# A change to a kernel

A Trainium2 kernel in raw Bass. Each change is traced through the code before it is run; then its result is given, and at the end why.

## The inputs

From the reference program:

~~~python
kernel_name = 'mk_adj_resnorm_d1_adj_256_2992c4'
_drawn_inputs = setup_inputs
def setup_inputs(seed: int = 0):
    np.random.seed(seed)
    _w = jnp.asarray
    def _rec_inputs():
        import jax
        import jax.numpy as jnp
        _gk = jax.random.key(seed)
        x = -0.000929 + 1 * jax.random.normal(jax.random.fold_in(_gk, 1), (8192, 256), jnp.float32)
        _a = jax.random.bernoulli(jax.random.fold_in(_gk, 2), 0.000976562, (8192, 8192))
        _a = jnp.logical_or(_a, jnp.swapaxes(_a, -1, -2))
        _a = jnp.logical_or(_a, jnp.eye(8192, dtype=bool))
        adj = _a.astype(jnp.int32)
        return x, adj
    x, adj = _rec_inputs()
    def _L0_gnn_setup():
        import jax, jax.numpy as jnp
        import numpy as np
        N = 4096
        IN_F = 256
        OUT_F = 64
        HEADS = 4
        NEG_SLOPE = 0.2
        key = jax.random.key(seed)
        k1, k2, k3, k4 = jax.random.split(key, 4)
        x = jax.random.normal(k1, (N, IN_F), dtype=jnp.float32)
        W = jax.random.normal(k2, (HEADS, IN_F, OUT_F), dtype=jnp.float32) * (1.0 / np.sqrt(IN_F))
        a = jax.random.normal(k3, (HEADS, 2 * OUT_F), dtype=jnp.float32) * (1.0 / np.sqrt(2 * OUT_F))
        adj_matrix = jax.random.randint(k4, (N, N), 0, 2, dtype=jnp.int32)
        return {'x': x, 'W': W, 'a': a, 'adj_matrix': adj_matrix}
    _L0_gnn_all = _L0_gnn_setup()
    _L0_gnn_in = {k: v for k, v in _L0_gnn_all.items() if k in ('W', 'a', )}
    del _L0_gnn_all
    return {
        "x": x,
        "adj": adj,
        "L0_gnn_W": _L0_gnn_in["W"],
        "L0_gnn_a": _L0_gnn_in["a"],
    }
def setup_inputs(seed=0):
    import zlib
    import numpy as np
    out = dict(_drawn_inputs(seed))
    spreads = {}
    factors = {}
    for name, (base, spread) in spreads.items():
        noise = np.random.default_rng([zlib.crc32(name.encode()), seed]).standard_normal(out[name].shape)
        drawn = base * np.exp(spread * noise) if base else spread * noise
        out[name] = jnp.asarray(drawn.astype(out[name].dtype))
    for name, factor in factors.items():
        out[name] = (out[name] * factor).astype(out[name].dtype)
    return out
~~~

## The kernel

This version passes the check below.

~~~python
import concourse.bass as bass
from concourse import mybir
from contextlib import ExitStack
def gat_residual_norm(nc: bass.Bass, x: bass.AP, adj: bass.AP, W: bass.AP, a: bass.AP, out: bass.AP):
    fp32 = mybir.dt.float32
    fp16 = mybir.dt.float16
    fp8 = mybir.dt.float8e5
    fp8e4 = mybir.dt.float8e4
    u32 = mybir.dt.uint32
    i32 = mybir.dt.int32
    i8 = mybir.dt.int8
    u8 = mybir.dt.uint8
    ALU = mybir.AluOpType
    ACT = mybir.ActivationFunctionType
    AX = mybir.AxisListType
    PE = [mybir.EngineType.PE]
    RMAX = bass.bass_isa.ReduceOp.max
    P = 128
    N, F = x.shape
    H, _, O = W.shape
    B = 4
    T = 8
    CW = B * P
    RW = T * P
    NG = N // CW
    NC = N // RW
    NP = NC * H
    R = N // P
    KF = F // P
    VO = O + 1
    HV = 4 * VO
    SV = B * HV
    WX = F + 2 * H
    NB = 4
    UN = 2 * NG
    HALF = NG // 2
    SLOPE = 0.2
    EPS = 1e-5
    LOW = 2.0 ** 14
    EDGE = (0x40404040, 0x04040404)
    assert N % RW == 0 and F == KF * P and H == 4 and H * O == F and NG % NB == 0
    ctx = ExitStack()
    with ctx:
        def sb(name, shape, dt):
            return ctx.enter_context(nc.sbuf_tensor(name, shape, dt))
        def sem(name):
            return ctx.enter_context(nc.semaphore(name))
        AT = sb("AT", [P, NG, B, 2, P], u32)
        raw = sb("raw", [P, 4, B, CW], i32)
        nat = sb("nat", [P, 2, CW, B], u8)
        d_all = sb("d_all", [P, R, H], fp32)
        ab = sb("ab", [P, R, H, 2], fp32)
        ident = sb("ident", [P, P], fp32)
        mx = sb("mx", [P, H], fp32)
        M = sb("M", [P, H], fp32)
        rden = sb("rden", [P, T], fp32)
        stats = sb("stats", [P, T, 6], fp32)
        mv = sb("mv", [P, T, 2], fp32)
        rstd = sb("rstd", [P, T], fp32)
        half = sb("half", [P, T], fp32)
        shift = sb("shift", [P, T], fp32)
        big = sb("big", [P, 24144], fp32)
        def words(start, n):
            return big[:, start:start + n]
        Vr = words(0, 8320).bitcast(fp16)
        sgn = words(8320, 4096).bitcast(i8).rearrange("p (n b i) -> p n b i", n=NB, b=B)
        y = words(12416, 2048).rearrange("p (t f) -> p t f", t=T)
        u = words(14464, 1040).rearrange("p (q v) -> p q v", v=VO)
        neg = words(16384, 4096).bitcast(fp8).rearrange("p (n b i) -> p n b i", n=NB, b=B)
        srow = words(20544, 2048).rearrange("p (n i) -> p n i", n=2)
        xt = words(0, R * F).rearrange("p (r h o) -> p r h o", h=H, o=O)
        Vst = [words(16384 + n * 2080, 2080).bitcast(fp16).rearrange("p (h b v) -> p h b v", h=H, b=B) for n in range(2)]
        Wx = words(20544, KF * WX).rearrange("p (k n) -> p k n", k=KF)
        aB = words(21072, H * 2 * O).rearrange("p (h n) -> p h n", h=H)
        prod = words(21584, KF * F).rearrange("p (k h o) -> p k h o", k=KF, h=H)
        sT = words(22096, H * P)[0:R, :].rearrange("r (h p) -> r h p", h=H)
        s_all, dM, tM, tN, tP, e2 = [words(22608 + n * R * H, R * H).rearrange("p (r h) -> p r h", h=H) for n in range(6)]
        e1 = dM
        late = AT[:, HALF:NG].rearrange("p g b s i -> p (g b s i)").bitcast(fp32)
        xg = [late[:, n * B * F:(n + 1) * B * F].rearrange("p (b f) -> p b f", b=B) for n in range(2)]
        xT = [late[:, (2 + n) * B * F:(3 + n) * B * F].rearrange("p (k b q) -> p k b q", k=KF, b=B) for n in range(2)]
        UW = B * H * VO
        U1 = [late[:, n * UW:(n + 1) * UW].rearrange("p (h b v) -> p h b v", b=B, h=H) for n in range(2)]
        U2 = [late[:, (2 + n) * UW:(3 + n) * UW].rearrange("p (h b v) -> p h b v", b=B, h=H) for n in range(2)]
        acc = ctx.enter_context(nc.psum_tensor("acc", [P, 6, 512], fp32))
        tp = ctx.enter_context(nc.psum_tensor("tp", [P, 2, 512], fp32))
        s_dram = nc.dram_tensor("s_rows", [H, N], fp32, kind="Internal").ap()
        v_dram = nc.dram_tensor("v_parts", [H, NG, P, SV], fp16, kind="Internal").ap()
        w_in = sem("w_in")
        a_in = sem("a_in")
        x_in = [sem("x_in0"), sem("x_in1")]
        ident_set = sem("ident_set")
        prod_done = sem("prod_done")
        wx_done = sem("wx_done")
        xTp_done = sem("xTp_done")
        xT_done = sem("xT_done")
        xt_done = sem("xt_done")
        xt_kept = sem("xt_kept")
        mx_done = sem("mx_done")
        M_done = sem("M_done")
        exp_in = sem("exp_in")
        exp_done = sem("exp_done")
        nd_done = sem("nd_done")
        scaled = sem("scaled")
        sTp_done = sem("sTp_done")
        sT_done = sem("sT_done")
        s_out = sem("s_out")
        U1_done = sem("U1_done")
        U2_done = sem("U2_done")
        hi_done = sem("hi_done")
        lo_done = sem("lo_done")
        v_out = [sem("v_out0"), sem("v_out1")]
        v_in = [sem(f"v_in{g}") for g in range(NG)]
        raw_in = [sem(f"raw_in{k}") for k in range(4)]
        conv_done = sem("conv_done")
        tp_done = sem("tp_done")
        at_done = sem("at_done")
        row_in = [sem("row_in0"), sem("row_in1")]
        cmp_done = sem("cmp_done")
        sgn_done = sem("sgn_done")
        pos_done = sem("pos_done")
        neg_done = sem("neg_done")
        sums_done = sem("sums_done")
        part_done = sem("part_done")
        low_done = sem("low_done")
        u_done = sem("u_done")
        wu_done = sem("wu_done")
        join_done = sem("join_done")
        rden_done = sem("rden_done")
        tr_done = sem("tr_done")
        added = sem("added")
        res_in = sem("res_in")
        stats_done = sem("stats_done")
        mv_done = sem("mv_done")
        pow_done = sem("pow_done")
        shift_done = sem("shift_done")
        norm_done = sem("norm_done")
        out_done = sem("out_done")
        pe_passed = sem("pe_passed")
        pool_passed = sem("pool_passed")
        dve_passed = sem("dve_passed")
        block = ctx.enter_context(nc.Block())
        adj_v = adj.rearrange("(c p t) (g w) -> c g p t w", p=P, t=B, w=CW)
        x_v = x.rearrange("(g b p) f -> g p b f", p=P, b=B)
        res_v = x.rearrange("(c t p) f -> c p t f", p=P, t=T)
        out_v = out.rearrange("(c t p) f -> c p t f", p=P, t=T)
        s_v = s_dram.rearrange("h (c w) -> h c w", w=RW)
        sgnu = sgn.bitcast(u8)
        pos = sgn.bitcast(fp8)
        natw = [nat[:, n].rearrange("p w t -> p (w t)").bitcast(fp32) for n in range(2)]
        dflat = d_all[:, :, :].rearrange("p r h -> p (r h)")
        def word(t, n):
            return t[:, n].rearrange("p b i -> p (b i)").bitcast(u32)
        def edges(g):
            return AT[:, g].rearrange("p b s i -> p (b s i)")
        def xt_of(g):
            return xt[:, bass.ds(g * B, B)].rearrange("p b h o -> p h b o")
        def e_row(e, g):
            return e[:, bass.ds(g * B, B), :].rearrange("p b h -> p h b")
        def e_of(e, g):
            return e_row(e, g).unsqueeze(3).broadcast_to([P, H, B, O])
        def V_part(n, part):
            return Vst[n].rearrange("p h b v -> p (h b) v")[:, :, part * VO:(part + 1) * VO]
        def rows_of(U):
            return U.rearrange("p h b v -> p (h b) v")
        def slot(t, cd):
            q = t * 2 + cd
            return q // 3, (q % 3) * 2 * VO
        PIECES = ((0, 6), (6, 12), (12, 15), (15, 16))
        PART_OF_ROWS = (0, 0, 0, 1, 1, 1, 2, 2)
        def acc_piece(piece, part):
            q0, q1 = PIECES[piece]
            n = min(3, q1 - q0)
            v = acc[:, q0 // 3:(q1 + 2) // 3, 0:n * 2 * VO].rearrange("p k (s n) -> p k s n", s=n)
            return v[:, :, :, part * VO:(part + 1) * VO]
        def u_piece(piece):
            q0, q1 = PIECES[piece]
            n = min(3, q1 - q0)
            return u[:, q0:q1, :].rearrange("p (k s) v -> p k s v", s=n)
        def scalar_blocks(g):
            return B - g % 2
        def made_at(first, s):
            if not first:
                return [s // 2] if s % 2 == 0 else []
            if s < NG:
                return [k - UN for k in range(NG, UN) if (k - NG) * 2 // 3 == s]
            return [k for k in range(UN) if k * 3 // 2 == s - NG]
        def kept_at(first, after_first, s):
            if first:
                return [k for z in range(max(0, s - 2), s - 1) for k in made_at(True, z)]
            if s < 3:
                return [k - UN for z in range(s + 4 * NG - (2 if after_first else 3), s + 4 * NG - (1 if after_first else 2))
                        if z < 4 * NG for k in made_at(after_first, z)]
            return made_at(False, s - 3)
        @block.sync
        def _(sp):
            for k in range(KF):
                sp.dma_start(Wx[:, k, 0:F].rearrange("p (h o) -> p h o", h=H),
                             W[:, k * P:(k + 1) * P, :].rearrange("h p o -> p h o")).then_inc(w_in, 16)
            sp.dma_start(aB, a.rearrange("(q h) n -> q h n", q=1).broadcast_to([P, H, 2 * O])).then_inc(a_in, 16)
            def load(c, u):
                sp.wait_ge(conv_done, c * UN + u + 1)
                sp.dma_start(raw[:, u % 4], adj_v[2 * c + u % 2, u // 2]).then_inc(raw_in[u % 4], 16)
            with sp.Fori(0, NG // 4) as i:
                for n in range(4):
                    sp.wait_ge(xTp_done, 4 * i + n + 1)
                    sp.dma_start(xg[n % 2], x_v[4 * i + n]).then_inc(x_in[n % 2], 16)
                    sp.wait_ge(conv_done, 4 * i + n + 1)
                    sp.dma_start(raw[:, n], adj_v[n % 2, 2 * i + n // 2]).then_inc(raw_in[n], 16)
            for k in range(NG, NG + 4):
                load(0, k)
            def load_rows(c, h):
                sp.dma_start(srow[:, h % 2, :], s_v[h, c].partition_broadcast(P)).then_inc(row_in[h % 2], 16)
            def load_V(h, g):
                sp.dma_start(Vr[:, g * SV:(g + 1) * SV], v_dram[h, g]).then_inc(v_in[g], 16)
            sp.wait_ge(s_out, 16)
            load_rows(0, 0)
            with sp.Fori(0, HALF) as i:
                for n in range(2):
                    sp.wait_ge(lo_done, 2 * i + n + 3)
                    sp.dma_start(v_dram[:, 2 * i + n].rearrange("h p v -> p h v"),
                                 Vst[n].rearrange("p h b v -> p h (b v)")).then_inc(v_out[n], 16)
            sp.wait_ge(lo_done, NG + 2)
            sp.wait_ge(U2_done, 2 * NG)
            sp.wait_ge(hi_done, 2 * NG)
            for g in range(NG):
                sp.wait_ge(v_out[g % 2], 16 * (g // 2 + 2))
                load_V(0, g)
            def chunk(c, first=False, more=2):
                for h in range(H):
                    for g in range(NG):
                        s = h * NG + g
                        z = s - 2
                        if not (first and z < 0) and not (more == 0 and h == H - 1 and g >= 2):
                            sp.wait_ge(sums_done, 4 * NG * c + z + 5)
                            load_V((z // NG + 1) % H, z % NG)
                        if g == 3 and h < H - 1:
                            load_rows(c, h + 1)
                        if g == 3 and h == H - 1 and more:
                            load_rows(c + 1, 0)
                        for k in made_at(first, s):
                            ahead = (k + 4) // UN + 1
                            if ahead <= more:
                                load(c + ahead, (k + 4) % UN)
            chunk(0, first=True)
            with sp.Fori(1, NC - 2) as c:
                chunk(c)
            chunk(NC - 2, more=1)
            chunk(NC - 1, more=0)
        @block.gpsimd
        def _(pool):
            nc.gpsimd.memset(ident[:, :], 0.0).then_inc(ident_set, 1)
            pool.wait_ge(ident_set, 1)
            nc.gpsimd.affine_select(out=ident[:, :], in_=ident[:, :], compare_op=ALU.not_equal, fill=1.0,
                                    base=0, pattern=[[-1, P]], channel_multiplier=1).then_inc(ident_set, 1)
            nc.gpsimd.memset(half[:, :], -0.5).then_inc(ident_set, 1)
            pool.wait_ge(mx_done, 1)
            nc.gpsimd.partition_all_reduce(M[:, :], mx[:, :], P, RMAX).then_inc(M_done, 1)
            with pool.Fori(0, NG // 2) as i:
                for n in range(2):
                    g = 2 * i + n
                    pool.wait_ge(scaled, 2)
                    pool.wait_ge(lo_done, g + 1)
                    nc.gpsimd.tensor_tensor(out=U2[n][:, :, :, 0:O], in0=xt_of(g), in1=e_of(e2, g),
                                            op=ALU.mult).then_inc(U2_done, 1)
                    nc.gpsimd.tensor_copy(U2[n][:, :, :, O], e_row(e2, g)).then_inc(U2_done, 1)
            def load_res(c):
                pool.dma_start(y[:, :, :], res_v[c]).then_inc(res_in, 16)
            def deviation(c):
                pool.wait_ge(mv_done, c + 1)
                pool.sem_inc(pool_passed, 1)
                nc.gpsimd.tensor_scalar(rstd[:, :], mv[:, :, 1], EPS, None, ALU.add).then_inc(pow_done, 1)
                pool.wait_ge(pow_done, 2 * c + 1)
                nc.gpsimd.tensor_tensor(out=rstd[:, :], in0=rstd[:, :], in1=half[:, :], op=ALU.pow).then_inc(pow_done, 1)
                nc.gpsimd.tensor_scalar(shift[:, :], mv[:, :, 0], -1.0, None, ALU.mult).then_inc(shift_done, 1)
                pool.wait_ge(pow_done, 2 * c + 2)
                pool.wait_ge(shift_done, 2 * c + 1)
                nc.gpsimd.tensor_tensor(out=shift[:, :], in0=shift[:, :], in1=rstd[:, :], op=ALU.mult).then_inc(shift_done, 1)
            def store(c):
                pool.wait_ge(norm_done, T * c + T)
                pool.dma_start(out_v[c], y[:, :, :]).then_inc(out_done, 16)
            pool.wait_ge(lo_done, NG + 2)
            pool.wait_ge(U2_done, 2 * NG)
            load_res(0)
            def chunk(c):
                deviation(c - 1)
                store(c - 1)
                pool.wait_ge(out_done, 16 * c)
                load_res(c)
            with pool.Fori(1, NC) as c:
                chunk(c)
            deviation(NC - 1)
            store(NC - 1)
            pool.wait_ge(out_done, 16 * NC)
        @block.scalar
        def _(act):
            with act.Fori(0, NG // 2) as i:
                for n in range(2):
                    g = 2 * i + n
                    act.wait_ge(xTp_done, g + 3)
                    act.wait_ge(xt_done, g + 1)
                    nc.scalar.activation(xT[n].rearrange("p k b q -> p (k b q)"),
                                         acc[:, 0:2, :].rearrange("p k n -> p (k n)"), ACT.Copy).then_inc(xT_done, 1)
            act.wait_ge(sTp_done, 1)
            act.wait_ge(wx_done, 2)
            nc.scalar.activation(sT.rearrange("r h p -> r (h p)"), acc[0:R, 0, 0:H * P], ACT.Copy).then_inc(sT_done, 1)
            act.wait_ge(sT_done, 1)
            act.dma_start(s_dram.rearrange("h (r p) -> r h p", p=P), sT).then_inc(s_out, 16)
            act.wait_ge(exp_in, 4)
            nc.scalar.activation(e2, dM, ACT.Exp, scale=SLOPE).then_inc(exp_done, 1)
            act.wait_ge(exp_done, 1)
            nc.scalar.activation(e1, dM, ACT.Exp).then_inc(exp_done, 1)
            nc.scalar.activation(ab[:, :, :, 0], tN, ACT.Exp).then_inc(exp_done, 1)
            nc.scalar.activation(ab[:, :, :, 1], tP, ACT.Exp).then_inc(exp_done, 1)
            act.sem_inc(v_out[0], 16)
            act.sem_inc(v_out[1], 16)
            with act.Fori(0, NG // 2) as i:
                for n in range(2):
                    g = 2 * i + n
                    act.wait_ge(U1_done, 2 * g + 2)
                    act.wait_ge(U2_done, 2 * g + 2)
                    act.wait_ge(v_out[n], 16 * i + 16)
                    nc.scalar.activation(V_part(n, 0), rows_of(U1[n]), ACT.Copy, scale=1.0 / LOW).then_inc(hi_done, 1)
                    nc.scalar.activation(V_part(n, 2), rows_of(U2[n]), ACT.Copy, scale=1.0 / LOW).then_inc(hi_done, 1)
            def sign(g, h, b):
                r = (g * B + b) * H + h
                return nc.scalar.activation(sgn[:, g % NB, b, :], srow[:, h % 2, :], ACT.Sign,
                                            bias=dflat[:, r:r + 1], scale=-1.0)
            def low(p, part):
                if part < 2:
                    act.wait_ge(part_done, 2 * p + part + 1)
                else:
                    act.wait_ge(sums_done, (p + 1) * NG + 4)
                if part == 0:
                    act.wait_ge(added, p + 1)
                for piece in ((0,), (1,), (2, 3))[part]:
                    ins = nc.scalar.activation(u_piece(piece), acc_piece(piece, 1), ACT.Copy, scale=1.0 / LOW)
                ins.then_inc(low_done, 1)
            def normalise(c, ts):
                act.wait_ge(shift_done, 2 * c + 2)
                for t in ts:
                    nc.scalar.activation(y[:, t, :], y[:, t, :], ACT.Identity, bias=shift[:, t:t + 1],
                                         scale=rstd[:, t:t + 1]).then_inc(norm_done, 1)
            def chunk(c, first=False):
                for h in range(H):
                    p = c * H + h
                    act.wait_ge(row_in[h % 2], 32 * c + 16 * (h // 2 + 1))
                    for g in range(NG):
                        act.wait_ge(sums_done, p * NG + g + 1)
                        for b in range(scalar_blocks(g)):
                            ins = sign(g, h, b)
                            if b == scalar_blocks(g) - 1:
                                ins.then_inc(sgn_done, 1)
                            if g == 2 and b > 0 and not (first and h == 0):
                                low(p - 1, b - 1)
                        if g in (12, 13, 14, 15) and h == 0 and not first:
                            normalise(c - 1, (2 * g - 24, 2 * g - 23))
            act.wait_ge(nd_done, 1)
            act.wait_ge(lo_done, NG + 2)
            act.wait_ge(U2_done, 2 * NG)
            chunk(0, first=True)
            with act.Fori(1, NC) as c:
                chunk(c)
            for part in range(3):
                low(NP - 1, part)
            normalise(NC - 1, range(T))
        @block.vector
        def _(dve):
            dve.sem_inc(xTp_done, 2)
            dve.sem_inc(xt_done, 2)
            dve.sem_inc(conv_done, 4)
            dve.sem_inc(sums_done, 4)
            dve.sem_inc(neg_done, 4)
            dve.sem_inc(u_done, 3)
            dve.sem_inc(added, 1)
            dve.sem_inc(lo_done, 2)
            dve.sem_inc(xt_kept, 1)
            dve.sem_inc(at_done, 2)
            dve.sem_inc(tp_done, 2)
            dve.sem_inc(xT_done, 1)
            dve.wait_ge(w_in, 16 * KF)
            dve.wait_ge(a_in, 16)
            wv = Wx[:, :, 0:F].rearrange("p k (h o) -> p k h o", h=H)
            for n in range(2):
                for k in range(KF):
                    if n and k == 0:
                        dve.wait_ge(wx_done, 1)
                    nc.vector.tensor_tensor(out=prod[:, k], in0=wv[:, k], in1=aB[:, :, n * O:(n + 1) * O],
                                            op=ALU.mult).then_inc(prod_done, 1)
                dve.wait_ge(prod_done, KF * (n + 1))
                nc.vector.tensor_reduce(Wx[:, :, F + n * H:F + (n + 1) * H], prod, AX.X, ALU.add).then_inc(wx_done, 1)
            def leave(g):
                dve.wait_ge(xt_done, g + 3)
                nc.vector.tensor_copy(xt[:, bass.ds(g * B, B)].rearrange("p b h o -> p b (h o)"), acc[:, 2:2 + B, 0:F])
                nc.vector.tensor_copy(s_all[:, bass.ds(g * B, B), :], acc[:, 2:2 + B, F:F + H])
                nc.vector.tensor_copy(d_all[:, bass.ds(g * B, B), :], acc[:, 2:2 + B, F + H:WX]).then_inc(xt_kept, 1)
            def convert(k, u, plane):
                dve.wait_ge(raw_in[u % 4], 16 * (k // 4) + 16 if isinstance(k, int) else 4 * (k - u % 4) + 16)
                dve.wait_ge(tp_done, k + 1)
                dve.sem_inc(dve_passed, 1)
                to = nat[:, u % 2].rearrange("p (z w) t -> p z t w", z=2)
                of = raw[:, u % 4].rearrange("p t (z w) -> p z t w", z=2)
                if plane == 0:
                    nc.vector.tensor_scalar(to.bitcast(fp8e4), of, 0.0, 1.0, ALU.is_gt, ALU.add, saturate=False).then_inc(conv_done, 1)
                else:
                    nc.vector.tensor_scalar(to, of, 0.0, 59.0, ALU.is_gt, ALU.add).then_inc(conv_done, 1)
            def keep(k, u, plane, fresh=False, n=0, g=0):
                dve.wait_ge(tp_done, k + 3)
                if not fresh:
                    z = (g - u // 2) % NG
                    dve.wait_ge(pos_done if z == 0 else neg_done, n + 1 if z == 0 else n - z + 5)
                to = AT[:, u // 2, :, u % 2, :]
                of = tp[:, u % 2, :].bitcast(u32).rearrange("p (b i) -> p b i", b=B)
                if fresh:
                    nc.vector.tensor_scalar(to, of, EDGE[0], None, ALU.bitwise_and).then_inc(at_done, 1)
                else:
                    nc.vector.scalar_tensor_tensor(out=to, in0=to, scalar=EDGE[1 - plane], in1=of,
                                                   op0=ALU.bitwise_and, op1=ALU.bitwise_or).then_inc(at_done, 1)
            for g in range(NG):
                convert(g, g, 0)
                leave(g)
                if g:
                    keep(g - 1, g - 1, 0, fresh=True)
            dve.wait_ge(xt_kept, NG + 1)
            nc.vector.tensor_reduce(mx[:, :], d_all[:, :, :].rearrange("p r h -> p h r"), AX.X, ALU.max).then_inc(mx_done, 1)
            keep(NG - 1, NG - 1, 0, fresh=True)
            dve.wait_ge(M_done, 1)
            Mb = M[:, :].unsqueeze(1).broadcast_to([P, R, H])
            nc.vector.tensor_tensor(out=dM, in0=d_all[:, :, :], in1=Mb, op=ALU.subtract).then_inc(exp_in, 1)
            nc.vector.tensor_tensor(out=tM, in0=s_all, in1=Mb, op=ALU.add).then_inc(exp_in, 1)
            dve.wait_ge(exp_in, 2)
            nc.vector.tensor_scalar(dflat, dflat, -1.0, None, ALU.mult).then_inc(nd_done, 1)
            nc.vector.tensor_scalar(tN, tM, 1.0 - SLOPE, 0.0, ALU.mult, ALU.min).then_inc(exp_in, 1)
            nc.vector.tensor_scalar(tP, tM, SLOPE - 1.0, 0.0, ALU.mult, ALU.min).then_inc(exp_in, 1)
            dve.wait_ge(exp_done, 4)
            nc.vector.tensor_scalar(e1, e1, LOW, None, ALU.mult).then_inc(scaled, 1)
            nc.vector.tensor_scalar(e2, e2, LOW, None, ALU.mult).then_inc(scaled, 1)
            dve.wait_ge(scaled, 2)
            def table1(g, n):
                nc.vector.tensor_tensor(out=U1[n][:, :, :, 0:O], in0=xt_of(g), in1=e_of(e1, g), op=ALU.mult).then_inc(U1_done, 1)
                nc.vector.tensor_copy(U1[n][:, :, :, O], e_row(e1, g)).then_inc(U1_done, 1)
            def lows(g, n):
                dve.wait_ge(hi_done, 2 * g + 2)
                nc.vector.scalar_tensor_tensor(out=V_part(n, 1), in0=V_part(n, 0), scalar=-LOW, in1=rows_of(U1[n]),
                                               op0=ALU.mult, op1=ALU.add)
                nc.vector.scalar_tensor_tensor(out=V_part(n, 3), in0=V_part(n, 2), scalar=-LOW, in1=rows_of(U2[n]),
                                               op0=ALU.mult, op1=ALU.add).then_inc(lo_done, 1)
            table1(0, 0)
            with dve.Fori(0, HALF - 1) as i:
                table1(2 * i + 1, 1)
                lows(2 * i, 0)
                dve.wait_ge(lo_done, 2 * i + 3)
                table1(2 * i + 2, 0)
                lows(2 * i + 1, 1)
                dve.wait_ge(lo_done, 2 * i + 4)
            table1(NG - 1, 1)
            lows(NG - 2, 0)
            lows(NG - 1, 1)
            dve.wait_ge(lo_done, NG + 2)
            for n in range(2):
                dve.wait_ge(v_out[n], 16 * (HALF + 1))
            def compares(n, g, h):
                dve.wait_ge(sums_done, n + 1)
                for b in range(scalar_blocks(g), B):
                    r = (g * B + b) * H + h
                    ins = nc.vector.tensor_scalar(sgnu[:, g % NB, b, :], srow[:, h % 2, :], dflat[:, r:r + 1], 255.0,
                                                  ALU.is_gt, ALU.mult)
                ins.then_inc(cmp_done, 1)
            def masks_of(n, g, plane, cmps, kept):
                dve.wait_ge(at_done, kept)
                dve.wait_ge(cmp_done, cmps)
                dve.wait_ge(sgn_done, n + 1)
                nc.vector.scalar_tensor_tensor(out=word(sgn, g % NB), in0=word(sgn, g % NB), scalar=EDGE[plane], in1=edges(g),
                                               op0=ALU.bitwise_and, op1=ALU.bitwise_and).then_inc(pos_done, 1)
            def rest_of(n, g, plane, kept):
                dve.wait_ge(at_done, kept)
                dve.wait_ge(sums_done, n + 1)
                dve.wait_ge(pos_done, n + 1)
                nc.vector.scalar_tensor_tensor(out=word(neg, g % NB), in0=edges(g), scalar=EDGE[plane], in1=word(sgn, g % NB),
                                               op0=ALU.bitwise_and, op1=ALU.bitwise_xor).then_inc(neg_done, 1)
            def high(p, part):
                dve.wait_ge(low_done, 3 * p + part + 1)
                for piece in ((0,), (1,), (2, 3))[part]:
                    ins = nc.vector.tensor_tensor(out=u_piece(piece), in0=u_piece(piece), in1=acc_piece(piece, 0), op=ALU.add)
                ins.then_inc(u_done, 1)
            def weigh(p, ec, eh):
                dve.wait_ge(u_done, 3 * p + 6)
                w = ab[:, bass.ds(ec * T, T), eh, :]
                u4 = u.rearrange("p (t c) v -> p t c v", c=2)
                nc.vector.tensor_tensor(out=u4, in0=u4, in1=w.unsqueeze(3).broadcast_to([P, T, 2, VO]),
                                        op=ALU.mult).then_inc(wu_done, 1)
            def join(p):
                dve.wait_ge(wu_done, p + 1)
                u4 = u.rearrange("p (t c) v -> p t c v", c=2)
                nc.vector.tensor_tensor(out=u4[:, :, 0], in0=u4[:, :, 0], in1=u4[:, :, 1], op=ALU.add).then_inc(join_done, 1)
            def inverse(p):
                dve.wait_ge(join_done, p + 1)
                nc.vector.reciprocal(rden[:, :], u.rearrange("p (t c) v -> p t c v", c=2)[:, :, 0, O]).then_inc(rden_done, 1)
            def divide(p):
                dve.wait_ge(rden_done, p + 1)
                u4 = u.rearrange("p (t c) v -> p t c v", c=2)
                nc.vector.tensor_tensor(out=u4[:, :, 1, 0:O], in0=u4[:, :, 0, 0:O],
                                        in1=rden[:, :].unsqueeze(2).broadcast_to([P, T, O]), op=ALU.mult).then_inc(tr_done, 1)
            def add_on(p, ec, eh):
                dve.wait_ge(res_in, 16 * ec + 16)
                dve.wait_ge(tr_done, p + 1)
                u4 = u.rearrange("p (t c) v -> p t c v", c=2)
                yh = y[:, :, eh * O:(eh + 1) * O]
                nc.vector.tensor_tensor(out=yh, in0=yh, in1=u4[:, :, 1, 0:O], op=ALU.add).then_inc(added, 1)
            def moments(c, ts):
                dve.wait_ge(added, 4 * c + 5)
                for t in ts:
                    nc.vector.bn_stats(stats[:, t, :], y[:, t, :]).then_inc(stats_done, 1)
            def spread(c):
                dve.wait_ge(stats_done, T * c + T)
                dve.sem_inc(dve_passed, 1)
                for t in range(T):
                    ins = nc.vector.bn_aggr(mv[:, t, :], stats[:, t, :])
                ins.then_inc(mv_done, 1)
            def chunk(c, plane, first=False, after_first=False, more=True):
                last = [UN * c + 2 * g + 4 for g in range(NG)]
                for h in range(H):
                    dve.wait_ge(row_in[h % 2], 32 * c + 16 * (h // 2 + 1))
                    for g in range(NG):
                        s = h * NG + g
                        n = c * H * NG + s
                        p = c * H + h - 1
                        ec, eh = (c - 1, H - 1) if h == 0 else (c, h - 1)
                        ended = not (first and h == 0)
                        masks_of(n, g, plane, c * H * HALF + h * HALF + (g + 1) // 2, last[g])
                        if g < NG - 1:
                            if scalar_blocks(g + 1) < B:
                                compares(n + 1, g + 1, h)
                        for k in kept_at(first, after_first, s):
                            if k < 0:
                                keep(UN * (c + 1) + k, k + UN, plane, first, n, g)
                                last[(k + UN) // 2] = UN * (c + 1) + k + 3
                            elif more:
                                keep(UN * (c + 1) + k, k, 1 - plane, False, n, g)
                                last[k // 2] = UN * (c + 1) + k + 3
                        if g == 2:
                            rest_of(n, g, plane, last[g])
                        for k in made_at(first, s):
                            if k < 0:
                                convert(UN * (c + 1) + k, k + UN, plane)
                            elif more:
                                convert(UN * (c + 1) + k, k, 1 - plane)
                        if g != 2:
                            rest_of(n, g, plane, last[g])
                        if ended:
                            if g == 2:
                                for part in range(3):
                                    high(p, part)
                            if g == 3:
                                weigh(p, ec, eh)
                            if g == 4:
                                join(p)
                            if g == 5:
                                inverse(p)
                            if g == 6:
                                divide(p)
                            if g == 7:
                                add_on(p, ec, eh)
                        if h == 0 and not first:
                            if g == 8:
                                moments(c - 1, range(0, 4))
                            if g == 9:
                                moments(c - 1, range(4, T))
                            if g == 10:
                                spread(c - 1)
            chunk(0, 0, first=True)
            chunk(1, 1, after_first=True)
            with dve.Fori(1, NC // 2 - 1) as i:
                chunk(2 * i, 0)
                chunk(2 * i + 1, 1)
            chunk(NC - 2, 0)
            chunk(NC - 1, 1, more=False)
            for part in range(3):
                high(NP - 1, part)
            weigh(NP - 1, NC - 1, H - 1)
            join(NP - 1)
            inverse(NP - 1)
            divide(NP - 1)
            add_on(NP - 1, NC - 1, H - 1)
            moments(NC - 1, range(T))
            spread(NC - 1)
        @block.tensor
        def _(pe):
            pe.wait_ge(ident_set, 3)
            def turn_x(g, n, i):
                pe.wait_ge(x_in[n], 16 * i + 16)
                pe.wait_ge(xT_done, g + 1)
                for k in range(KF):
                    for b in range(B):
                        ins = nc.tensor.transpose(acc[:, k, b * P:(b + 1) * P], xg[n][:, b, k * P:(k + 1) * P], ident[:, :])
                ins.then_inc(xTp_done, 1)
            def project(g, n):
                pe.wait_ge(xT_done, g + 2)
                pe.wait_ge(xt_kept, g + 1)
                for b in range(B):
                    for k in range(KF):
                        ins = nc.tensor.matmul(acc[:, 2 + b, 0:WX], xT[n][:, k, b, :], Wx[:, k, :],
                                               start=(k == 0), stop=(k == KF - 1))
                ins.then_inc(xt_done, 1)
            def turn_masks(k, u):
                pe.wait_ge(conv_done, k + 5)
                pe.wait_ge(at_done, k + 1)
                for b in range(B):
                    ins = nc.tensor.transpose(tp[:, u % 2, b * P:(b + 1) * P], natw[u % 2][:, b * P:(b + 1) * P], ident[:, :])
                ins.then_inc(tp_done, 1)
            turn_x(0, 0, 0)
            pe.wait_ge(wx_done, 2)
            with pe.Fori(0, NG // 2 - 1) as i:
                turn_x(2 * i + 1, 1, i)
                project(2 * i, 0)
                turn_masks(2 * i, 0)
                turn_x(2 * i + 2, 0, i + 1)
                project(2 * i + 1, 1)
                turn_masks(2 * i + 1, 1)
            turn_x(NG - 1, 1, NG // 2 - 1)
            project(NG - 2, 0)
            turn_masks(NG - 2, 0)
            project(NG - 1, 1)
            turn_masks(NG - 1, 1)
            pe.wait_ge(xt_kept, NG + 1)
            for h in range(H):
                ins = nc.tensor.transpose(acc[0:R, 0, h * P:(h + 1) * P], s_all[:, :, h], ident[:, :])
            ins.then_inc(sTp_done, 1)
            pe.wait_ge(sT_done, 1)
            def sums(p, g):
                pe.wait_ge(neg_done, p * NG + g + 5)
                pe.wait_ge(v_in[g], 16 * p + 16)
                pe.sem_inc(pe_passed, 1)
                opened = set()
                def add(b, cd, t):
                    m = (pos, neg)[cd]
                    k, o = slot(t, cd)
                    opens = g == 0 and k not in opened
                    opened.add(k)
                    v = g * SV + b * HV + cd * 2 * VO
                    return nc.tensor.matmul(acc[:, k, o:o + 2 * VO], m[:, g % NB, b, t * P:(t + 1) * P], Vr[:, v:v + 2 * VO],
                                            start=opens, stop=False, skip_group_check=True)
                if g in (0, NG - 1):
                    for t in range(T):
                        if g == 0 and t in (0, 3, 6):
                            pe.wait_ge(u_done, 3 * p + PART_OF_ROWS[t] + 1)
                            pe.sem_inc(pe_passed, 1)
                        for b in range(B):
                            for cd in range(2):
                                ins = add(b, cd, t)
                        if g == NG - 1 and t in (2, 5):
                            ins.then_inc(part_done, 1)
                else:
                    for b in range(B):
                        for cd in range(2):
                            for t in range(T):
                                ins = add(b, cd, t)
                ins.then_inc(sums_done, 1)
            def one_pass(p, units):
                for g in range(NG):
                    for k, u in units(g):
                        turn_masks(k, u)
                    sums(p, g)
            for h in range(H):
                one_pass(h, lambda g, h=h: [(UN + k, k % UN) for k in made_at(True, h * NG + g)])
            with nc.Fori(H, NP - H, engines=PE, hint_back_edge=True) as p:
                one_pass(p, lambda g: [((p + H) * HALF + g // 2, g // 2)] if g % 2 == 0 else [])
            with nc.Fori(NP - H, NP, engines=PE, hint_back_edge=True) as p:
                one_pass(p, lambda g: [])
_INS = ['x', 'adj', 'L0_gnn_W', 'L0_gnn_a']
_OUTS = [((8192, 256), 'float32')]
def kernel(**inputs):
    import numpy as _np
    import concourse.bacc as _bacc
    from concourse import mybir as _mybir
    from concourse.bass_utils import run_bass_kernel_spmd as _run
    nc = _bacc.Bacc("TRN2", target_bir_lowering=False, num_devices=1)
    arrays, args = {}, []
    for name in _INS:
        a = _np.ascontiguousarray(inputs[name])
        arrays[f"in_{name}_dram"] = a
        args.append(nc.dram_tensor(f"in_{name}_dram", a.shape, _mybir.dt.from_np(a.dtype), kind="ExternalInput").ap())
    for i, (shape, dtype) in enumerate(_OUTS):
        dt = _mybir.dt.from_np(_np.dtype(dtype))
        args.append(nc.dram_tensor(f"out_{i}_dram", shape, dt, kind="ExternalOutput").ap())
    gat_residual_norm(nc, *args)
    r = _run(nc, [arrays], core_ids=[0])
    return r.results[0]["out_0_dram"]
~~~

## The check

Each version is built for the chip and then run in the instruction-level simulator with its race detector on. The run must end, and the outputs must be finite and agree with the reference within bounds. A version can fail by a data race, a semaphore race, a deadlock, NaN or inf, wrong values, a read of memory that it has not written, or a refusal by the build. The simulator fills memory that was never written with NaN and refuses most reads of bytes that still belong to an earlier tile. The race detector takes semaphore waits and drains, with what follows from them, as order. Queue order serves between TensorE's matmuls and transposes, except in the row-tile case below; on another engine it does not order a compute instruction's write after an earlier compute instruction's read, whatever the distance. It also counts as data races, when nothing orders them, two engines on one PSUM bank and 32-partition quadrant, reads included; two matmuls from different row tiles of one tiling mode into one bank and quadrant; and two Pool instructions in which different Q7 cores both read or both write the same 16 partitions, the cores being counted from each operand's start partition. A wait on an engine's compute instruction covers its earlier compute instructions. Most reads of SBUF or PSUM bytes last written under another tensor's name are refused, padding included.

## Change 1, to the kernel above

~~~diff
--- before.py
+++ after.py
@@ -59,12 +59,12 @@
         rstd = sb("rstd", [P, T], fp32)
         half = sb("half", [P, T], fp32)
         shift = sb("shift", [P, T], fp32)
-        big = sb("big", [P, 24144], fp32)
+        big = sb("big", [P, 26192], fp32)
         def words(start, n):
             return big[:, start:start + n]
         Vr = words(0, 8320).bitcast(fp16)
         sgn = words(8320, 4096).bitcast(i8).rearrange("p (n b i) -> p n b i", n=NB, b=B)
-        y = words(12416, 2048).rearrange("p (t f) -> p t f", t=T)
+        y = [words(start, 2048).rearrange("p (t f) -> p t f", t=T) for start in (12416, 24144)]
         u = words(14464, 1040).rearrange("p (q v) -> p q v", v=VO)
         neg = words(16384, 4096).bitcast(fp8).rearrange("p (n b i) -> p n b i", n=NB, b=B)
         srow = words(20544, 2048).rearrange("p (n i) -> p n i", n=2)
@@ -264,8 +264,8 @@
                     nc.gpsimd.tensor_tensor(out=U2[n][:, :, :, 0:O], in0=xt_of(g), in1=e_of(e2, g),
                                             op=ALU.mult).then_inc(U2_done, 1)
                     nc.gpsimd.tensor_copy(U2[n][:, :, :, O], e_row(e2, g)).then_inc(U2_done, 1)
-            def load_res(c):
-                pool.dma_start(y[:, :, :], res_v[c]).then_inc(res_in, 16)
+            def load_res(c, n):
+                pool.dma_start(y[n], res_v[c]).then_inc(res_in, 16)
             def deviation(c):
                 pool.wait_ge(mv_done, c + 1)
                 pool.sem_inc(pool_passed, 1)
@@ -276,21 +276,24 @@
                 pool.wait_ge(pow_done, 2 * c + 2)
                 pool.wait_ge(shift_done, 2 * c + 1)
                 nc.gpsimd.tensor_tensor(out=shift[:, :], in0=shift[:, :], in1=rstd[:, :], op=ALU.mult).then_inc(shift_done, 1)
-            def store(c):
+            def store(c, n):
                 pool.wait_ge(norm_done, T * c + T)
-                pool.dma_start(out_v[c], y[:, :, :]).then_inc(out_done, 16)
+                pool.dma_start(out_v[c], y[n]).then_inc(out_done, 16)
             pool.wait_ge(lo_done, NG + 2)
             pool.wait_ge(U2_done, 2 * NG)
-            load_res(0)
-            def chunk(c):
-                deviation(c - 1)
-                store(c - 1)
-                pool.wait_ge(out_done, 16 * c)
-                load_res(c)
-            with pool.Fori(1, NC) as c:
-                chunk(c)
-            deviation(NC - 1)
-            store(NC - 1)
+            load_res(0, 0)
+            load_res(1, 1)
+            def chunk(c, n):
+                deviation(c)
+                store(c, n)
+                pool.wait_ge(out_done, 16 * c + 16)
+                load_res(c + 2, n)
+            with pool.Fori(0, NC // 2 - 1) as i:
+                chunk(2 * i, 0)
+                chunk(2 * i + 1, 1)
+            for c in (NC - 2, NC - 1):
+                deviation(c)
+                store(c, c % 2)
             pool.wait_ge(out_done, 16 * NC)
         @block.scalar
         def _(act):
@@ -336,12 +339,12 @@
                 for piece in ((0,), (1,), (2, 3))[part]:
                     ins = nc.scalar.activation(u_piece(piece), acc_piece(piece, 1), ACT.Copy, scale=1.0 / LOW)
                 ins.then_inc(low_done, 1)
-            def normalise(c, ts):
+            def normalise(c, n, ts):
                 act.wait_ge(shift_done, 2 * c + 2)
                 for t in ts:
-                    nc.scalar.activation(y[:, t, :], y[:, t, :], ACT.Identity, bias=shift[:, t:t + 1],
+                    nc.scalar.activation(y[n][:, t, :], y[n][:, t, :], ACT.Identity, bias=shift[:, t:t + 1],
                                          scale=rstd[:, t:t + 1]).then_inc(norm_done, 1)
-            def chunk(c, first=False):
+            def chunk(c, n, first=False):
                 for h in range(H):
                     p = c * H + h
                     act.wait_ge(row_in[h % 2], 32 * c + 16 * (h // 2 + 1))
@@ -351,19 +354,21 @@
                             ins = sign(g, h, b)
                             if b == scalar_blocks(g) - 1:
                                 ins.then_inc(sgn_done, 1)
-                            if g == 2 and b > 0 and not (first and h == 0):
-                                low(p - 1, b - 1)
-                        if g in (12, 13, 14, 15) and h == 0 and not first:
-                            normalise(c - 1, (2 * g - 24, 2 * g - 23))
+                            if g == 2 and b < 3 and not (first and h == 0):
+                                low(p - 1, b)
+                        if h == 1 and g >= 8 and not first:
+                            normalise(c - 1, 1 - n, (g - 8,))
             act.wait_ge(nd_done, 1)
             act.wait_ge(lo_done, NG + 2)
             act.wait_ge(U2_done, 2 * NG)
-            chunk(0, first=True)
-            with act.Fori(1, NC) as c:
-                chunk(c)
+            chunk(0, 0, first=True)
+            with act.Fori(0, NC // 2 - 1) as i:
+                chunk(2 * i + 1, 1)
+                chunk(2 * i + 2, 0)
+            chunk(NC - 1, 1)
             for part in range(3):
                 low(NP - 1, part)
-            normalise(NC - 1, range(T))
+            normalise(NC - 1, (NC - 1) % 2, range(T))
         @block.vector
         def _(dve):
             dve.sem_inc(xTp_done, 2)
@@ -501,16 +506,16 @@
                 u4 = u.rearrange("p (t c) v -> p t c v", c=2)
                 nc.vector.tensor_tensor(out=u4[:, :, 1, 0:O], in0=u4[:, :, 0, 0:O],
                                         in1=rden[:, :].unsqueeze(2).broadcast_to([P, T, O]), op=ALU.mult).then_inc(tr_done, 1)
-            def add_on(p, ec, eh):
+            def add_on(p, ec, eh, n):
                 dve.wait_ge(res_in, 16 * ec + 16)
                 dve.wait_ge(tr_done, p + 1)
                 u4 = u.rearrange("p (t c) v -> p t c v", c=2)
-                yh = y[:, :, eh * O:(eh + 1) * O]
+                yh = y[n][:, :, eh * O:(eh + 1) * O]
                 nc.vector.tensor_tensor(out=yh, in0=yh, in1=u4[:, :, 1, 0:O], op=ALU.add).then_inc(added, 1)
-            def moments(c, ts):
+            def moments(c, n, ts):
                 dve.wait_ge(added, 4 * c + 5)
                 for t in ts:
-                    nc.vector.bn_stats(stats[:, t, :], y[:, t, :]).then_inc(stats_done, 1)
+                    nc.vector.bn_stats(stats[:, t, :], y[n][:, t, :]).then_inc(stats_done, 1)
             def spread(c):
                 dve.wait_ge(stats_done, T * c + T)
                 dve.sem_inc(dve_passed, 1)
@@ -528,6 +533,8 @@
                         ec, eh = (c - 1, H - 1) if h == 0 else (c, h - 1)
                         ended = not (first and h == 0)
                         masks_of(n, g, plane, c * H * HALF + h * HALF + (g + 1) // 2, last[g])
+                        if ended and g == 1:
+                            high(p, 0)
                         if g < NG - 1:
                             if scalar_blocks(g + 1) < B:
                                 compares(n + 1, g + 1, h)
@@ -538,34 +545,31 @@
                             elif more:
                                 keep(UN * (c + 1) + k, k, 1 - plane, False, n, g)
                                 last[k // 2] = UN * (c + 1) + k + 3
-                        if g == 2:
-                            rest_of(n, g, plane, last[g])
                         for k in made_at(first, s):
                             if k < 0:
                                 convert(UN * (c + 1) + k, k + UN, plane)
                             elif more:
                                 convert(UN * (c + 1) + k, k, 1 - plane)
-                        if g != 2:
-                            rest_of(n, g, plane, last[g])
+                        rest_of(n, g, plane, last[g])
                         if ended:
+                            if g == 1:
+                                high(p, 1)
+                                high(p, 2)
                             if g == 2:
-                                for part in range(3):
-                                    high(p, part)
+                                weigh(p, ec, eh)
                             if g == 3:
-                                weigh(p, ec, eh)
+                                join(p)
                             if g == 4:
-                                join(p)
+                                inverse(p)
                             if g == 5:
-                                inverse(p)
+                                divide(p)
                             if g == 6:
-                                divide(p)
-                            if g == 7:
-                                add_on(p, ec, eh)
+                                add_on(p, ec, eh, 1 - plane if h == 0 else plane)
                         if h == 0 and not first:
                             if g == 8:
-                                moments(c - 1, range(0, 4))
+                                moments(c - 1, 1 - plane, range(0, 4))
                             if g == 9:
-                                moments(c - 1, range(4, T))
+                                moments(c - 1, 1 - plane, range(4, T))
                             if g == 10:
                                 spread(c - 1)
             chunk(0, 0, first=True)
@@ -581,8 +585,8 @@
             join(NP - 1)
             inverse(NP - 1)
             divide(NP - 1)
-            add_on(NP - 1, NC - 1, H - 1)
-            moments(NC - 1, range(T))
+            add_on(NP - 1, NC - 1, H - 1, 1)
+            moments(NC - 1, 1, range(T))
             spread(NC - 1)
         @block.tensor
         def _(pe):
@@ -628,7 +632,7 @@
             ins.then_inc(sTp_done, 1)
             pe.wait_ge(sT_done, 1)
             def sums(p, g):
-                pe.wait_ge(neg_done, p * NG + g + 5)
+                pe.wait_ge(pos_done, p * NG + g + 1)
                 pe.wait_ge(v_in[g], 16 * p + 16)
                 pe.sem_inc(pe_passed, 1)
                 opened = set()
@@ -641,6 +645,8 @@
                     return nc.tensor.matmul(acc[:, k, o:o + 2 * VO], m[:, g % NB, b, t * P:(t + 1) * P], Vr[:, v:v + 2 * VO],
                                             start=opens, stop=False, skip_group_check=True)
                 if g in (0, NG - 1):
+                    pe.wait_ge(neg_done, p * NG + g + 5)
+                    pe.sem_inc(pe_passed, 1)
                     for t in range(T):
                         if g == 0 and t in (0, 3, 6):
                             pe.wait_ge(u_done, 3 * p + PART_OF_ROWS[t] + 1)
@@ -651,8 +657,11 @@
                         if g == NG - 1 and t in (2, 5):
                             ins.then_inc(part_done, 1)
                 else:
-                    for b in range(B):
-                        for cd in range(2):
+                    for cd in range(2):
+                        if cd:
+                            pe.wait_ge(neg_done, p * NG + g + 5)
+                            pe.sem_inc(pe_passed, 1)
+                        for b in range(B):
                             for t in range(T):
                                 ins = add(b, cd, t)
                 ins.then_inc(sums_done, 1)
~~~

### Trace

1. Diff, in order.
- `big` grows from 24144 to 26192 words. `y` becomes two slots at words 12416 and 24144.
- Pool: `load_res(c, n)` and `store(c, n)` take a slot. Two loads go out before the loop, and `load_res(c + 2, n)` follows store c. The semaphores are `res_in`, `out_done` and `norm_done`.
- ScalarE: `normalise` takes a slot and moves to h == 1, g 8..15. `low(p - 1, b)` runs at b 0..2 of g == 2. The chunk loop is unrolled by two.
- VectorE: `add_on` and `moments` take a slot. `high(p, 0)` sits after `masks_of` at g == 1, with parts 1 and 2 after `rest_of`. `weigh` to `add_on` move one g earlier, and the special place of `rest_of` at g == 2 goes.
- TensorE: `sums` waits first for `pos_done`, and for `neg_done` before the cd == 1 half (at the start for g 0 and 15).

2. Space in bytes per partition. AT takes 65536, raw 32768, nat 4096, d_all 1024, ab 2048 and ident 512. The small tensors take 16+16+32+192+64+32+32+32 = 416. `big` takes 104768. The total is 211168. The Trainium skill's SBUF page leaves about 208 KiB, so about 1,600 bytes remain. It fits, with little padding expected.

3. Aliases. `e2` ends at 22608 + 6*256 = 24144, exactly where y[1] starts, and y[1] ends at 26192. Its first writer is `load_res(1, 1)`. y[0] lies inside `xt`, and both loads stay behind `lo_done` NG + 2 and `U2_done` 2*NG. Nothing stale is read.

4. Slot indices. VectorE's plane equals c % 2. `add_on` at h == 0 has ec = c-1 and slot `1 - plane`, and `moments` uses the same slot. ScalarE: the loop i = 0..2 covers chunks 1..6 with n = 1, 0, then chunk 7 with n = 1, and `normalise(c - 1, 1 - n)` agrees. Pool: i = 0..2 gives c = 0..5 and loads 2..7, then c = 6, 7. Values will be right if the order holds.

5. Can the new TensorE order read unfinished masks? `pos_done` has no initial credit, and `p * NG + g + 1` is the tick of unit n. `neg_done` has credit 4, so +5 is right. While TensorE reads pos, `rest_of` only reads sgn and writes neg. ScalarE overwrites a sgn slot after `sums_done` n + 1, meaning unit n-4 finished, and that unit waited for its neg. Start flags are set only at g == 0, whose t order is unchanged. No fault here.

6. Does `high` at g == 1 deadlock? Take p = 1 (h = 1 of chunk 0). VectorE at s = 17 waits for `low_done` 1. ScalarE at g == 2 waits for `sums_done` 19, so unit 14 is done, then `part_done` 1 from unit 15 and `added` 1, which is preset. Unit 15 needs masks VectorE made at step 15. Between `high(0)` and `high(1)` stand keep, convert and `rest_of`. Keep at s = 17 takes the unit made at 15, turned by TensorE before unit 15's sums. Convert at 17 has k = 33 and needs `tp_done` 34, with credit 2 unit 31, made at step 10. In a steady pass g == 1 has no convert, and its keep takes the unit made at g == 14. None waits for the new pass's sums(p, 0), which itself waits for `u_done`. At s = 49 convert takes k = 22 and needs unit 20, turned in the previous pass. There is no cycle.

7. PSUM banks. Part 0 covers banks 0 and 1, part 1 banks 2 and 3, part 2 banks 4 and 5. `high(p, part)` waits for `low_done` of its part while ScalarE may read the next part, in different banks. TensorE writes banks 0 and 1 after `u_done` 3p+1, and t = 3 waits for 3p+2. `low` part 0 overwrites `u` only after `added` p+1, so the earlier pass's `add_on` is over. Ordered.

8. The `res_in` chain used to order Pool's read of mv in `deviation(c-1)` before `spread(c)`. Is that lost? ScalarE waits for `shift_done` 2c in chunk c at h == 1, its h == 2 signs raise `sgn_done`, and VectorE's `masks_of` waits for that before `spread(c)` in chunk c+1. The chain is replaced. rstd and shift: Pool's `store(c-1)` waited for `norm_done` 8c before `deviation(c)` writes them. Covered.

9. Convert before `rest_of` at g == 2: convert needs `raw_in` loaded about eight steps earlier and `tp_done` of unit k-2, turned about four steps earlier. It does not touch sgn or neg. Harmless.

10. Reload of y. `load_res(c + 2, n)` follows `out_done` 16c + 16, and each store in the loop is awaited before the next. At the end stores 6 and 7 may be in flight together, but the only wait is for 128, the full total. Sound.

11. Is the load side counted as well? Pool runs
`load_res(0, 0)`
`load_res(1, 1)`
back to back, both `.then_inc(res_in, 16)` on one semaphore. VectorE's first `add_on` has ec = 0 and runs `dve.wait_ge(res_in, 16 * ec + 16)`, so it waits for 16 while 32 can arrive. The DMA page says that completions are not ordered by queue, and that two in-flight DMAs sharing one semaphore can meet the wait with the later one's increments. Nothing makes all of load 0's increments land before the first of load 1's. Before the change `load_res(c)` followed `out_done` 16*c, which followed `norm_done`, and so the earlier `add_on` wait, leaving one load in flight.

12. The same repeats in the loop. `load_res(2, 0)` goes out after chunk 0's store, and that chain contains only the wait for 16. Load 1 may still be open, with the wait for 32 ahead. The increments of load 2 could help meet it.

13. Is there another wait that covers load 0? `low` waits for `added`, `moments` for `added`, and `out_done` counts stores only. No wait for 32 stands before the first `add_on`. The other streams show one load in flight per semaphore (`row_in` pair, `raw_in` of four, `v_in` per g), or one wait for the total (`w_in`).

14. Weighing. The space, deadlock, bank, mask and mv questions close. The open one is `res_in`: a wait for 16 that either of two unordered DMAs can meet, present on every schedule in the program's order. Its consequence would be an unordered access to y[0], but the ambiguous wait is met first. The forecast is a semaphore race on `res_in`. The remaining doubt is whether the detector treats two Pool DMAs on one queue as completing in order, which the skill does not support.

Verdict before the run: it fails with a semaphore race (chance of passing: 10 in 100).

### Result

The version failed with a semaphore race.

~~~text
SemaphoreRace: DVE (I-3883) waits for semaphore $164 res_in >= 16, which can be met by Pool (I-1339) (incremented it to 16) and also by Pool (I-1340) (incremented it to 32): on hardware the wait may pass after either.
~~~

## Trying a fix

Step 11 found it: `res_in >= 16` on DVE (I-3883) is the first `add_on` wait, and Pool's I-1339 and I-1340 are the two opening loads. Each slot of `y` needs its own semaphore; load c is number (c - n)/2 + 1 there.

~~~diff
--- before.py
+++ after.py
@@ -130,5 +130,5 @@
         tr_done = sem("tr_done")
         added = sem("added")
-        res_in = sem("res_in")
+        res_in = [sem("res_in0"), sem("res_in1")]
         stats_done = sem("stats_done")
         mv_done = sem("mv_done")
@@ -266,5 +266,5 @@
                     nc.gpsimd.tensor_copy(U2[n][:, :, :, O], e_row(e2, g)).then_inc(U2_done, 1)
             def load_res(c, n):
-                pool.dma_start(y[n], res_v[c]).then_inc(res_in, 16)
+                pool.dma_start(y[n], res_v[c]).then_inc(res_in[n], 16)
             def deviation(c):
                 pool.wait_ge(mv_done, c + 1)
@@ -508,5 +508,5 @@
                                         in1=rden[:, :].unsqueeze(2).broadcast_to([P, T, O]), op=ALU.mult).then_inc(tr_done, 1)
             def add_on(p, ec, eh, n):
-                dve.wait_ge(res_in, 16 * ec + 16)
+                dve.wait_ge(res_in[n], 8 * (ec - n) + 16)
                 dve.wait_ge(tr_done, p + 1)
                 u4 = u.rearrange("p (t c) v -> p t c v", c=2)
~~~

Each slot has one load in flight: `load_res(c + 2, n)` follows store c, hence the `add_on` wait for chunk c. The waits per slot run 16, 32, 48, 64, matching four loads, and `ec - n` is always even. One semaphore more is small. The remaining risk is a second race in the moved `high` steps or the split TensorE wait; the orders traced there hold, so a pass is likely. Chance of passing: 87 in 100.

The patched version passed the check.

The pass confirms that one semaphore per slot, with the recounted waits, removes the ambiguous wait; the patched version was not run on a chip. It cures the fault, adds no order between the two loads, and gives up nothing of the change except one more semaphore. "Each slot of `y` needs its own semaphore" is too strong: a wait for 32 before the first `add_on` would also cover load 0.

## Why change 1 failed

The Trainium skill's DMA page decides the case: two DMAs in flight must not share a semaphore on which a wait counts only one of them, since each adds separate +1s and one can fill the other's count. Before the change `load_res(c)` came after the wait on `out_done`, whose chain includes the earlier `add_on` waits.

A chip is exposed too: the wait could pass before all of y[0] has landed, so `add_on` could read stale words or have its sum overwritten. This was not run on a chip.

The trace in hindsight. Step 11 decided it, with step 13 showing that no other wait covers load 0.

Step 12 is false: "that chain contains only the wait for 16". `store(0)` needs `norm_done` 8, whose last part ScalarE does in chunk 1, h == 1, g == 15, after `sums_done` 96, so after unit 91. VectorE's `add_on` with ec = 1 stands at step 86 and has waited for 32. Only the opening pair is ambiguous.

Step 6 is false at "Keep at s = 17 takes the unit made at 15": `made_at(True, 15)` is empty, so no keep runs there. The absence of a cycle stands, and the patched version ran to the end.

The doubt of step 14, whether two Pool DMAs count as completing in order, is settled only for this wait: one queue does not order the two loads' increments on the shared semaphore.

To carry over. When a change lets two DMAs that raise one semaphore be in flight together, as with a second buffer loaded up front, check whether any wait on it counts only one of them. If so, give each slot its own semaphore and recount the thresholds, or wait for the total of both.
